# A change to a kernel

A Trainium2 kernel in Tile for eight cores. Each change is traced through the code before it is run; then its result is given, and at the end why.

## The reference

~~~python
import numpy as np
import jax
import jax.numpy as jnp
def _softmax(x, axis=-1):
    return jax.nn.softmax(x, axis=axis)
def _gelu(x):
    return jax.nn.gelu(x, approximate=True)
def _silu(x):
    return jax.nn.silu(x)
def _sigmoid(x):
    return jax.nn.sigmoid(x)
def _layernorm(x, axis=-1, eps=1e-05):
    m = jnp.mean(x, axis=axis, keepdims=True)
    v = jnp.var(x, axis=axis, keepdims=True)
    return (x - m) / jnp.sqrt(v + eps)
def _scatter_add(tgt, idx, src, axis=0):
    return tgt.at[idx].add(src)
def _segment_sum(src, seg, n):
    return jax.ops.segment_sum(src, seg, n)
kernel_name = 'mk_seq_postln_d1_jaxref_r8_d1ba2f'
def setup_float32(seed: int=0):
    np.random.seed(seed)
    _w = jnp.asarray
    def _L0_attn_setup():
        import jax, jax.numpy as jnp
        import numpy as np
        HIDDEN = 512
        NUM_HEADS = 32
        HEAD_DIM = HIDDEN // NUM_HEADS
        def _fp8_roundtrip(x):
            return x.astype(jnp.float8_e4m3fn).astype(jnp.float32)
        key = jax.random.key(0)
        ks = jax.random.split(key, 10)
        B, S = (2, 512)
        hidden_states = jax.random.normal(ks[0], (B, S, HIDDEN), dtype=jnp.float32)
        scale = 0.02
        def lin(kw, kb):
            w = jax.random.normal(kw, (HIDDEN, HIDDEN), dtype=jnp.float32) * scale
            b = jax.random.normal(kb, (HIDDEN,), dtype=jnp.float32) * scale
            return (w, b)
        wq, bq = lin(ks[1], ks[2])
        wk, bk = lin(ks[3], ks[4])
        wv, bv = lin(ks[5], ks[6])
        wl, bl = lin(ks[7], ks[8])
        wq, bq = (_fp8_roundtrip(wq), _fp8_roundtrip(bq))
        wk, bk = (_fp8_roundtrip(wk), _fp8_roundtrip(bk))
        wv, bv = (_fp8_roundtrip(wv), _fp8_roundtrip(bv))
        return {'hidden_states': hidden_states, 'wq': wq, 'bq': bq, 'wk': wk, 'bk': bk, 'wv': wv, 'bv': bv, 'wl': wl, 'bl': bl}
    _L0_attn_in = _L0_attn_setup()
    def _L0_ffn_setup():
        import jax, jax.numpy as jnp
        import numpy as np
        import math
        B, S, IN, OUT = (4, 256, 512, 512)
        E, R, K = (8, 64, 128)
        SCALE = 64.0 / 64.0
        MULTIPLIER = 1.0
        key = jax.random.key(0)
        ks = jax.random.split(key, 6)
        return {'x': jax.random.normal(ks[0], (B, S, IN), jnp.float32), 'W_org': jax.random.normal(ks[1], (OUT, IN), jnp.float32) * 0.02, 'lora_down': jax.random.normal(ks[2], (E, IN, R), jnp.float32) * 0.02, 'lora_up': jax.random.normal(ks[3], (E, R, OUT), jnp.float32) * 0.02, 'lora_keys': jax.random.normal(ks[4], (E, K), jnp.float32), 'Wq': jax.random.normal(ks[5], (K, IN), jnp.float32) * 0.02}
    _L0_ffn_in = _L0_ffn_setup()
    _d = {'L0_attn_hidden_states': _L0_attn_in['hidden_states'], 'L0_attn_wq': _L0_attn_in['wq'], 'L0_attn_bq': _L0_attn_in['bq'], 'L0_attn_wk': _L0_attn_in['wk'], 'L0_attn_bk': _L0_attn_in['bk'], 'L0_attn_wv': _L0_attn_in['wv'], 'L0_attn_bv': _L0_attn_in['bv'], 'L0_attn_wl': _L0_attn_in['wl'], 'L0_attn_bl': _L0_attn_in['bl'], 'L0_ffn_W_org': _L0_ffn_in['W_org'], 'L0_ffn_lora_down': _L0_ffn_in['lora_down'], 'L0_ffn_lora_up': _L0_ffn_in['lora_up'], 'L0_ffn_lora_keys': _L0_ffn_in['lora_keys'], 'L0_ffn_Wq': _L0_ffn_in['Wq']}
    _x0 = _d['L0_attn_hidden_states']
    _d['L0_attn_hidden_states'] = jax.random.normal(jax.random.fold_in(jax.random.key(0), 1), (4, 256, 512), dtype=_x0.dtype)
    del _x0
    return _d
def reference_float32(L0_attn_hidden_states, L0_attn_wq, L0_attn_bq, L0_attn_wk, L0_attn_bk, L0_attn_wv, L0_attn_bv, L0_attn_wl, L0_attn_bl, L0_ffn_W_org, L0_ffn_lora_down, L0_ffn_lora_up, L0_ffn_lora_keys, L0_ffn_Wq):
    def _L0_attn_ref(hidden_states, wq, bq, wk, bk, wv, bv, wl, bl):
        import jax, jax.numpy as jnp
        import numpy as np
        HIDDEN = 512
        NUM_HEADS = 32
        HEAD_DIM = HIDDEN // NUM_HEADS
        def _fp8_roundtrip(x):
            return x.astype(jnp.float8_e4m3fn).astype(jnp.float32)
        B, S, E = hidden_states.shape
        H, D = (NUM_HEADS, HEAD_DIM)
        q = (hidden_states @ wq.T + bq).reshape(B, S, H, D)
        k = (hidden_states @ wk.T + bk).reshape(B, S, H, D)
        v = (hidden_states @ wv.T + bv).reshape(B, S, H, D)
        latent = hidden_states @ wl.T + bl
        scores = jnp.einsum('bshd,bstd->bsht', q, k) / np.sqrt(D).astype(np.float32)
        probs = jax.nn.softmax(scores, axis=-1)
        context = jnp.einsum('bsht,bstd->bshd', probs, v).reshape(B, S, E)
        return context
    def _L0_ffn_ref(x, W_org, lora_down, lora_up, lora_keys, Wq):
        import jax, jax.numpy as jnp
        import numpy as np
        import math
        B, S, IN, OUT = (4, 256, 512, 512)
        E, R, K = (8, 64, 128)
        SCALE = 64.0 / 64.0
        MULTIPLIER = 1.0
        base = jnp.einsum('bsi,oi->bso', x, W_org)
        q = jnp.einsum('bi,ki->bk', x.mean(axis=1), Wq)
        scores = jnp.einsum('bk,ek->be', q, lora_keys) / math.sqrt(K)
        coeffs = jax.nn.softmax(scores, axis=-1)
        h = jnp.einsum('bsi,eir->bser', x, lora_down)
        delta = jnp.einsum('be,bser,ero->bso', coeffs, h, lora_up)
        return base + delta * (SCALE * MULTIPLIER)
    x = L0_attn_hidden_states
    x = _layernorm(x + _L0_attn_ref(x, L0_attn_wq, L0_attn_bq, L0_attn_wk, L0_attn_bk, L0_attn_wv, L0_attn_bv, L0_attn_wl, L0_attn_bl), axis=-1)
    x = _layernorm(x + _L0_ffn_ref(x, L0_ffn_W_org, L0_ffn_lora_down, L0_ffn_lora_up, L0_ffn_lora_keys, L0_ffn_Wq), axis=-1)
    return x
_drawn_inputs = setup_float32
def setup_float32(seed=0):
    import zlib
    import numpy as np
    out = dict(_drawn_inputs(seed))
    spreads = {}
    factors = {'L0_attn_wq': 3.133,
     'L0_attn_bq': 8.0,
     'L0_attn_wk': 2.825,
     'L0_attn_bk': 8.0,
     'L0_attn_bv': 8.0,
     'L0_ffn_lora_keys': 8.0,
     'L0_ffn_Wq': 8.0}
    for name, (base, spread) in spreads.items():
        noise = np.random.default_rng([zlib.crc32(name.encode()), seed]).standard_normal(out[name].shape)
        drawn = base * np.exp(spread * noise) if base else spread * noise
        out[name] = jnp.asarray(drawn.astype(out[name].dtype))
    for name, factor in factors.items():
        out[name] = (out[name] * factor).astype(out[name].dtype)
    return out
def setup_inputs():
    return {k: jnp.asarray(v).astype(jnp.bfloat16) for k, v in setup_float32(0).items()}
def reference(**inputs):
    out = reference_float32(**{k: v.astype(jnp.float32) for k, v in inputs.items()})
    return jax.tree.map(lambda v: v.astype(jnp.bfloat16), out)
~~~

## The kernel

This version passes the check below.

~~~python
from contextlib import ExitStack
from itertools import product
import concourse.bass as bass
import concourse.tile as tile
from concourse import mybir
from concourse.libnrt import get_dma_mask_from_physical, logical_to_physical_core_id
from concourse.masks import make_identity
BF = mybir.dt.bfloat16
F32 = mybir.dt.float32
ACT = mybir.ActivationFunctionType
ALU = mybir.AluOpType
AX = mybir.AxisListType
ET = mybir.EngineType
MESH = ("core_a", "core_b")
EPS = 1e-5
def input_shard_spec():
    return {"L0_attn_hidden_states": (MESH, "hbm", None)}
def _route(arm, rank):
    node = arm.logical - arm.logical % 8 + rank
    phys = logical_to_physical_core_id(node)
    return phys % 8, arm.pa.rid, get_dma_mask_from_physical(arm.pa.phys, phys)
def kernel(tc: tile.TileContext, ins: dict, outs: list) -> None:
    nc = tc.nc
    x_d = ins["L0_attn_hidden_states"][:].flatten_outer_dims()
    w_d = ins["L0_attn_wq"][:].rearrange("(p c) i -> p c i", c=4)
    wo_d = ins["L0_ffn_W_org"][:]
    down_d = ins["L0_ffn_lora_down"][:]
    up_d = ins["L0_ffn_lora_up"][:]
    keys_d = ins["L0_ffn_lora_keys"][:]
    fq_d = ins["L0_ffn_Wq"][:]
    out_d = outs[0][:].flatten_outer_dims()
    with tc.sbuf_pool(name="sb", bufs=1) as sb, tc.psum_pool(name="ps", bufs=1) as psp:
        keep = [psp.tile([128, 512], F32, name="bank%d" % b) for b in range(4)]
        early = tc.psum_pool(name="early", bufs=1)
        pool = early.__enter__()
        bank = [pool.tile([128, 512], F32, name="early%d" % b)[:] for b in range(4)]
        bank += [b[:] for b in keep]
        half = [b.bitcast(BF) for b in bank]
        recv = sb.tile([128, 8], F32, name="recv")
        gath = [sb.tile([128, 512], BF, name="gath%d" % r) for r in range(8)]
        mine = sb.tile([128, 512], BF, name="mine")
        coll = tc.collective(
            replica_groups=[list(range(8))],
            shared_outs=[recv[:]] + [g[:] for g in gath[1:]],
            sems=8,
        )
        order = tc.manual_schedule(engines={ET.PE, ET.Activation, ET.DVE, ET.SP, ET.Pool})
        with order, ExitStack() as stack:
            x = sb.tile([128, 512], BF, name="x")
            w0 = sb.tile([128, 4, 512], BF, name="w0")
            wt = {j: sb.tile([128, 4, 512], BF, name="wt%d" % j) for j in (1, 2)}
            wz = sb.tile([128, 512], BF, name="wz")
            nc.vector.memset(wz[:], 0.0)
            bias = [sb.tile([128, 512], BF, name="bias%d" % j) for j in range(3)]
            for j in range(3):
                nc.vector.memset(bias[j][:], 0.0)
            center = sb.tile([128, 128], BF, name="center")
            nc.vector.memset(center[:], -1.0 / 512.0)
            ident = sb.tile([128, 128], BF, name="ident")
            make_identity(nc, ident[:])
            nc.sync.dma_start(out=x[:], in_=x_d)
            for c in (slice(0, 1), slice(1, 2), slice(2, 4)):
                nc.sync.dma_start(out=w0[:, c], in_=w_d[:, c])
            nc.scalar.preload_act_table_set("natural_log_exp_and_others")
            for j, c in enumerate("qkv"):
                nc.gpsimd.dma_start(out=bias[j][0:1, :], in_=ins["L0_attn_b" + c][:].unsqueeze(0))
            fq = sb.tile([128, 512], BF, name="fq")
            keys = sb.tile([8, 128], BF, name="keys")
            wo = sb.tile([128, 4, 512], BF, name="wo")
            down = sb.tile([128, 8, 4, 64], BF, name="down")
            up = sb.tile([128, 4, 512], BF, name="up")
            for j, c in ((1, "k"), (2, "v")):
                nc.sync.dma_start_transpose(out=wt[j][:], in_=ins["L0_attn_w" + c][:])
            for c in range(4):
                nc.sync.dma_start(out=wo[:, c], in_=wo_d[c * 128 : c * 128 + 128])
            nc.sync.dma_start(out=fq[:], in_=fq_d)
            nc.sync.dma_start(out=keys[:], in_=keys_d)
            for e in (slice(0, 4), slice(4, 8)):
                nc.sync.dma_start(
                    out=down[:, e].rearrange("p e c r -> p e (c r)"),
                    in_=down_d[e].rearrange("e (p c) r -> p e (c r)", c=4),
                )
            for c in (slice(0, 2), slice(2, 4)):
                nc.sync.dma_start(
                    out=up[:, c],
                    in_=up_d.rearrange("e r o -> (e r) o").rearrange("(c p) o -> p c o", p=128)[:, c],
                )
            eps = sb.tile([128, 1], F32, name="eps")
            nc.vector.memset(eps[:], EPS)
            V = sb.tile([128, 32, 19], BF, name="V")
            nc.vector.memset(V[:, :, 16:17], 1.0)
            pmask = sb.tile([128, 2], F32, name="pmask")
            nc.vector.tensor_reduce(
                out=pmask[:],
                in_=ident[:].rearrange("p (a par d) -> p par a d", par=2, d=16),
                axis=AX.XY,
                op=ALU.add,
            )
            def vcopy(out, in_):
                nc.vector.tensor_copy(out=out, in_=in_)
            def acopy(out, in_):
                nc.scalar.copy(out=out, in_=in_)
            def busy(b, n, cols=512):
                for _ in range(n):
                    nc.tensor.matmul(
                        bank[b][:, 0:cols], lhsT=wz[:, 0:128], rhs=wz[:, 0:cols],
                        start=True, stop=True,
                    )
            PS = {(0, 0): 4, (0, 1): 5, (1, 0): 6, (1, 1): 7, (2, 0): 0, (2, 1): 1}
            TB = {(0, 0): 0, (0, 1): 2, (1, 0): 0, (1, 1): 2, (2, 0): 0, (2, 1): 2}
            ps = {
                key: bank[b][:, 0:256].rearrange("p (c n) -> p c n", c=2) for key, b in PS.items()
            }
            def bias_mm(j, hf, start):
                nc.tensor.matmul(
                    ps[j, hf],
                    lhsT=ident[:, 0:1].to_broadcast([128, 128]),
                    rhs=bias[j][:].rearrange("p (q c) -> p c q", c=4)[:, hf * 2 : hf * 2 + 2],
                    start=start,
                    stop=not start,
                )
            busy(7, 32, 64)
            xT = sb.tile([128, 4, 128], BF, name="xT")
            xTj = sb.tile([128, 4, 128], BF, name="xTj")
            hx = [half[b][:, 0:512].rearrange("p (c n) -> p c n", c=4) for b in range(8)]
            for ic in range(4):
                nc.tensor.transpose(
                    hx[4 + ic // 2][:, ic % 2, :], x[:, ic * 128 : (ic + 1) * 128], ident[:]
                )
            vcopy(xT[:, 0:2], hx[4][:, 0:2])
            acopy(xT[:, 2:4], hx[5][:, 0:2])
            for ic in range(4):
                nc.gpsimd.tensor_copy(
                    out=xTj[:, ic].rearrange("p (j tb r) -> p j tb r", j=4, tb=4),
                    in_=xT[:, ic].rearrange("p (tb j r) -> p j tb r", tb=4, j=4),
                )
            wT = {}
            def trans_w(j, hf):
                for g in range(8):
                        k, ic = (g // 4, g % 4) if hf == 0 else (g % 2, g // 2)
                        hb = half[TB[j, hf] + ic // 2].rearrange("p (i k m) -> p i k m", i=4, k=2)
                        nc.tensor.transpose(
                            hb[:, ic % 2, k, :],
                            w0[:, hf * 2 + k, ic * 128 : (ic + 1) * 128],
                            ident[:],
                        )
                wT[j, hf] = sb.tile([128, 4, 2, 128], BF, name="wT%d%d" % (j, hf))
            def evac_w(j, hf, part, eng=None):
                b = TB[j, hf] + part
                (eng or (vcopy, acopy)[part])(
                    wT[j, hf][:, part * 2 : part * 2 + 2].rearrange("p i k m -> p (i k m)"),
                    half[b][:, 0:512],
                )
            hd = [sb.tile([128, 32, 16], BF, name="hd%d" % j) for j in range(2)]
            def proj_mm(j, hf, first=False, last=True, ics=range(4)):
                for ic in ics:
                    nc.tensor.matmul(
                        ps[j, hf],
                        lhsT=(xTj if j == 2 else xT)[:, ic, :],
                        rhs=wT[j, hf][:, ic] if j == 0 else wt[j][:, ic].rearrange(
                            "p (q c) -> p c q", c=4
                        )[:, hf * 2 : hf * 2 + 2],
                        start=first and ic == 0,
                        stop=last and ic == 3,
                    )
            def proj_hd(j, hf):
                if j < 2:
                    out = hd[j][:, :, hf * 8 : hf * 8 + 8].rearrange("p t (c q) -> p c q t", c=2)
                else:
                    out = V[:, :, 0:16].rearrange("p t (q c) -> p c q t", c=4)
                    out = out[:, hf * 2 : hf * 2 + 2]
                high = half[PS[j, hf]][:, 1:512:2]
                nc.vector.transpose(
                    out=out, in_=high.rearrange("p (c h q) -> p c q h", c=2, q=4)
                )
            def dT(j, jj, b, k):
                nc.tensor.transpose(
                    hx[b][:, k, :],
                    hd[j][:, jj * 8 : jj * 8 + 8, :].rearrange("p t d -> p (t d)"),
                    ident[:],
                )
            trans_w(0, 0)
            evac_w(0, 0, 0)
            evac_w(0, 0, 1)
            busy(7, 1, 256)
            busy(7, 1, 64)
            trans_w(0, 1)
            evac_w(0, 1, 0, acopy)
            evac_w(0, 1, 1, vcopy)
            proj_mm(0, 0, first=True, last=False)
            bias_mm(0, 0, False)
            proj_hd(0, 0)
            proj_mm(0, 1, first=True, last=False)
            bias_mm(0, 1, False)
            proj_hd(0, 1)
            bias_mm(1, 0, True)
            proj_mm(1, 0)
            proj_hd(1, 0)
            bias_mm(1, 1, True)
            proj_mm(1, 1)
            proj_hd(1, 1)
            qs = sb.tile([128, 4, 4, 2, 32], BF, name="qs")
            hq = [hx[4 + g][:, 0:2].rearrange("p j (tb h) -> p j tb h", tb=4) for g in range(2)]
            for jj in range(4):
                dT(0, jj, 4 + jj // 2, jj % 2)
            for e in range(2):
                nc.vector.tensor_scalar(
                    out=qs[:, 0:2, :, e], in0=hq[0], scalar1=pmask[:, e : e + 1], scalar2=None,
                    op0=ALU.mult,
                )
                nc.scalar.activation(
                    qs[:, 2:4, :, e], hq[1], ACT.Copy, scale=pmask[:, e : e + 1]
                )
            ks = sb.tile([128, 4, 128], BF, name="ks")
            bias_mm(2, 0, True)
            for jj in range(4):
                dT(1, jj, 6 + jj // 2, jj % 2)
            vcopy(ks[:, 0:2], hx[6][:, 0:2])
            acopy(ks[:, 2:4], hx[7][:, 0:2])
            proj_mm(2, 0)
            proj_hd(2, 0)
            vh = V[:, :, 0:16].rearrange("p t (q g c) -> p g t q c", g=2, c=2)
            vs = sb.tile([128, 32, 4], F32, name="vs")
            nc.gpsimd.tensor_tensor(out=vs[:], in0=vh[:, 0, :, :, 0], in1=vh[:, 0, :, :, 1], op=ALU.add)
            nc.gpsimd.tensor_tensor(
                out=vs[:, :, 0:2], in0=vs[:, :, 0:2], in1=vs[:, :, 2:4], op=ALU.add
            )
            nc.gpsimd.tensor_tensor(
                out=V[:, :, 17:18], in0=vs[:, :, 0:1], in1=vs[:, :, 1:2], op=ALU.add
            )
            skip = sb.tile([128, 512], BF, name="skip")
            xsum = sb.tile([128, 1], F32, name="xsum")
            nc.scalar.activation(skip[:], x[:], ACT.Copy, accum_out=xsum[:])
            raws = sb.tile([128, 3, 33], BF, name="raws")
            rinv = sb.tile([128, 33], BF, name="rinv")
            nc.gpsimd.memset(raws[:, :, 32:33], 0.0)
            nc.gpsimd.memset(rinv[:, 32:33], 1.0)
            nc.gpsimd.tensor_copy(out=raws[:, 1, 32:33], in_=xsum[:])
            S = [bank[4 + rg] for rg in range(4)]
            for rg2, j, tb, rg1 in product(range(2), range(4), range(4), range(2)):
                rg = rg2 * 2 + rg1
                p, c = tb % 2 * 64, tb // 2 * 128 + j * 32
                nc.tensor.matmul(
                    S[rg][p : p + 64, c : c + 32],
                    lhsT=qs[rg * 32 : rg * 32 + 32, j, tb],
                    rhs=ks[rg * 32 : rg * 32 + 32, j, tb * 32 : tb * 32 + 32],
                    start=j == 0 and tb < 2,
                    stop=False,
                    skip_group_check=True,
                )
            nm = sb.tile([128, 4, 8], BF, name="nm")
            P = [sb.tile([128, 2, 128], BF, name="P%d" % rg) for rg in range(4)]
            PT = sb.tile([128, 4, 2, 128], BF, name="PT")
            def neg_max(rg):
                nc.vector.tensor_reduce(
                    out=nm[:, rg, :],
                    in_=S[rg][:, 0:256].rearrange("p (s t) -> p s t", t=32),
                    axis=AX.X,
                    op=ALU.max,
                    negate=True,
                )
            def sub_max(rg, act=True):
                nc.tensor.matmul(
                    S[rg][:, 0:256],
                    lhsT=ident[:],
                    rhs=nm[:, rg, :].unsqueeze(2).to_broadcast([128, 8, 32]),
                    start=False,
                    stop=True,
                    skip_group_check=True,
                )
                if act:
                    exp_p(rg)
            def exp_p(rg):
                nc.scalar.activation(
                    P[rg][:].rearrange("p b m -> p (b m)"), S[rg][:, 0:256], ACT.Exp, scale=0.25
                )
            def trans_p(rg):
                for e in range(2):
                    nc.tensor.transpose(hx[4 + rg][:, e, :], P[rg][:, e, :], ident[:])
            def context(rg):
                for e in range(2):
                    for tb in range(4):
                        for j in range(4):
                            a = rg * 2 + e
                            nc.tensor.matmul(
                                O[tb * 32 : tb * 32 + 32, j, a * 64 : a * 64 + 19],
                                lhsT=PT[j * 32 : j * 32 + 32, rg, tb // 2].rearrange(
                                    "p (g h) -> p g h", g=4
                                )[:, tb % 2 * 2 + e],
                                rhs=V[j * 32 : j * 32 + 32, tb * 8 + a, :],
                                start=True,
                                stop=True,
                            )
            bias_mm(2, 1, True)
            proj_mm(2, 1, ics=range(2))
            for rg in range(4):
                neg_max(rg)
                sub_max(rg)
                if rg < 2:
                    proj_mm(2, 1, ics=(rg + 2,))
            trans_p(0)
            trans_p(1)
            proj_hd(2, 1)
            with nc.allow_low_precision(reason="sums of eight bfloat16 values"):
                nc.vector.tensor_reduce(
                    out=V[:, :, 18:19], in_=vh[:, 1], axis=AX.XY, op=ALU.add
                )
            early.__exit__(None, None, None)
            mid = tc.psum_pool(name="mid", bufs=1)
            O = mid.__enter__().tile([128, 4, 512], F32, name="O")
            vcopy(PT[:, 0], hx[4][:, 0:2])
            trans_p(2)
            vcopy(PT[:, 1], hx[5][:, 0:2])
            acopy(PT[:, 2], hx[6][:, 0:2])
            trans_p(3)
            vcopy(PT[:, 3], hx[7][:, 0:2])
            for rg in range(4):
                context(rg)
            cc = stack.enter_context(coll)
            sem_x, sem_g = cc.sems[0], cc.sems
            kps = bank[5][:, 256:272]
            for k in range(4):
                nc.tensor.matmul(
                    kps[:, k * 4 : k * 4 + 4],
                    lhsT=keys[:],
                    rhs=ident[0:8, (k // 2 + k) % 2 : 8 : 2],
                    start=True,
                    stop=True,
                )
            keysT = sb.tile([128, 2, 2, 4], BF, name="keysT")
            nc.scalar.activation(
                keysT[:].rearrange("p k m c -> p (k m c)"), kps, ACT.Copy,
                scale=128.0**-0.5 / 256.0,
            )
            oh = [slice(0, 256), slice(256, 512)]
            Y = [keep[2 + hf][:, 0:256] for hf in range(2)]
            def trans_wo(c):
                b, col = WO[c]
                for oc in range(4):
                    nc.tensor.transpose(
                        half[b][:, col + oc * 128 : col + oc * 128 + 128], wo[:, oc, c::4], ident[:]
                    )
            def evac_wo(c, copy):
                b, col = WO[c]
                copy(woT[:, c], half[b][:, col : col + 512])
            WO = {0: (4, 0), 1: (4, 512), 2: (5, 0), 3: (0, 0)}
            for hf in range(2):
                nc.tensor.matmul(
                    Y[hf], lhsT=ident[:], rhs=x[:, oh[hf]], start=True, stop=False
                )
            woT = sb.tile([128, 4, 512], BF, name="woT")
            gps = keep[1][:, 320:384].rearrange("p (c e) -> p c e", c=4)
            gT = sb.tile([128, 4, 16], BF, name="gT")
            for c in range(4):
                nc.tensor.matmul(
                    gps[:, c, :],
                    lhsT=fq[:, c::4],
                    rhs=keysT[:].rearrange("p k m c -> p (k m c)"),
                    start=True,
                    stop=True,
                )
            acopy(gT[:], gps)
            trans_wo(0)
            trans_wo(1)
            evac_wo(0, acopy)
            evac_wo(1, acopy)
            high = O[:].rearrange("p j (a d) -> p (j a) d", d=64).bitcast(BF)[:, :, 1:38:2]
            raw = sb.tile([128, 16, 32], BF, name="raw")
            for ds in (slice(16, 19), slice(0, 8), slice(8, 16)):
                nc.vector.transpose(
                    out=raws[:, :, 0:32] if ds.start == 16 else raw[:, ds],
                    in_=high[:, :, ds].rearrange("p a d -> p d a"),
                )
                if ds.start == 0:
                    with nc.allow_low_precision(reason="the context is rounded to bfloat16"):
                        nc.vector.reciprocal(rinv[:, 0:32], raws[:, 0, 0:32])
            mid.__exit__(None, None, None)
            ctx = sb.tile([128, 32, 16], BF, name="ctx")
            late = tc.psum_pool(name="late", bufs=1)
            pool = late.__enter__()
            bank = [pool.tile([128, 512], F32, name="late%d" % b)[:] for b in range(4)]
            bank += [b[:] for b in keep]
            half = [b.bitcast(BF) for b in bank]
            hx = [h[:, 0:512].rearrange("p (c n) -> p c n", c=4) for h in half]
            gcp = keep[1][:, 400:464].rearrange("p (c e) -> p c e", c=4)
            gc = sb.tile([128, 4, 16], BF, name="gc")
            st = sb.tile([128, 2, 6], F32, name="sta")
            YT = [bank[2 + q][:, 0:256].rearrange("p (c n) -> p c n", c=2) for q in range(2)]
            nc.tensor.matmul(gcp, lhsT=ident[:], rhs=gT[:], start=True, stop=False)
            for c in range(4):
                nc.tensor.matmul(
                    gcp,
                    lhsT=center[:],
                    rhs=gT[:, c : c + 1, :].to_broadcast([128, 4, 16]),
                    start=False,
                    stop=c == 3,
                )
            def normalize(engine, ds, hf):
                hs = slice(hf * 16, hf * 16 + 16)
                engine.tensor_tensor(
                    out=ctx[:, hs, ds].rearrange("p h d -> p d h"),
                    in0=raw[:, ds, hs],
                    in1=rinv[:, hs].unsqueeze(1).to_broadcast([128, ds.stop - ds.start, 16]),
                    op=ALU.mult,
                )
            def y_mm(hf):
                nc.tensor.matmul(
                    Y[hf], lhsT=ident[:], rhs=ctx[:].rearrange("p h d -> p (h d)")[:, oh[hf]], start=False, stop=True
                )
            def yt_mm(c, res):
                src = x[:] if res else ctx[:].rearrange("p h d -> p (h d)")
                nc.tensor.matmul(
                    YT[c // 2][:, c % 2], lhsT=src[:, c::4], rhs=ident[:],
                    start=res and c % 2 == 0, stop=False, skip_group_check=True,
                )
            yt_mm(0, True)
            yt_mm(1, True)
            yt_mm(2, True)
            normalize(nc.gpsimd, slice(0, 4), 0)
            normalize(nc.vector, slice(4, 16), 0)
            y_mm(0)
            normalize(nc.gpsimd, slice(0, 4), 1)
            normalize(nc.vector, slice(4, 16), 1)
            yt_mm(3, True)
            y_mm(1)
            negm = sb.tile([128, 1], BF, name="negm")
            negj = sb.tile([128, 2, 33], F32, name="negj")
            with nc.allow_low_precision(reason="the mean enters a bfloat16 matmul"):
                nc.vector.tensor_tensor_reduce(
                    out=negj[:],
                    in0=raws[:, 1:3],
                    in1=rinv[:].unsqueeze(1).to_broadcast([128, 2, 33]),
                    scale=-1.0 / 512.0,
                    scalar=0.0,
                    op0=ALU.mult,
                    op1=ALU.add,
                    accum_out=negm[:],
                )
            ycT = sb.tile([128, 4, 128], BF, name="ycT")
            for q in range(2):
                yt_mm(q * 2, False)
                yt_mm(q * 2 + 1, False)
                nc.tensor.matmul(
                    YT[q],
                    lhsT=negm[:].to_broadcast([128, 128]),
                    rhs=ident[:].unsqueeze(1).to_broadcast([128, 2, 128]),
                    start=False,
                    stop=True,
                    skip_group_check=True,
                )
            acopy(gc[:], gcp)
            acopy(ycT[:, 0:2], YT[0])
            acopy(ycT[:, 2:4], YT[1])
            trans_wo(2)
            trans_wo(3)
            for hf in range(2):
                nc.vector.bn_stats(out=st[:, hf, :], in_=keep[2 + hf][:, 0:256])
            mv = sb.tile([128, 2], F32, name="mva")
            nc.vector.bn_aggr(out=mv[:], in_=st[:])
            lv = sb.tile([128, 2], F32, name="lv")
            r = sb.tile([128, 1], BF, name="r")
            nc.scalar.activation(lv[:, 0:1], mv[:, 1:2], ACT.Ln, bias=eps[:])
            nc.scalar.activation(r[:], lv[:, 0:1], ACT.Exp, scale=-0.5)
            yg = bank[0][:, 256:272]
            ygs = sb.tile([128, 16], BF, name="ygs")
            sc = bank[1][:, 256:272]
            part = sb.tile([128, 8], F32, name="part")
            h = sb.tile([128, 512], BF, name="h")
            def down_mm(hf, ics):
                for ic in ics:
                    nc.tensor.matmul(
                        bank[2 + hf][:, 0:256].rearrange("p (e r) -> p e r", e=4),
                        lhsT=ycT[:, ic, :],
                        rhs=down[:, hf * 4 : hf * 4 + 4, ic, :],
                        start=ic == 0,
                        stop=ic == 3,
                    )
                if ic == 3:
                    acopy(h[:, hf * 256 : hf * 256 + 256], bank[2 + hf][:, 0:256])
            for c in range(4):
                nc.tensor.matmul(yg, lhsT=ycT[:, c], rhs=gc[:, c], start=c == 0, stop=c == 3)
            vcopy(ygs[:], yg)
            down_mm(0, range(3))
            nc.tensor.matmul(
                sc, lhsT=r[:].to_broadcast([128, 128]), rhs=ygs[:], start=True, stop=True
            )
            down_mm(0, (3,))
            down_mm(1, range(4))
            evac_wo(2, vcopy)
            vcopy(part[0:64, :], sc[0:64, 0:8])
            acopy(part[64:128, :], sc[64:128, 8:16])
            eps2 = sb.tile([128, 1], F32, name="eps2")
            nc.vector.tensor_scalar(
                out=eps2[:], in0=mv[:, 1:2], scalar1=EPS, scalar2=EPS, op0=ALU.add, op1=ALU.mult
            )
            evac_wo(3, vcopy)
            n_x = None
            for arm in tc.SwitchCoreId([ET.Pool], n=128):
                pid, rid, mask = _route(arm, (arm.logical % 8) ^ 1)
                mask &= -mask
                n_x = bin(mask).count("1")
                cc.remote_dma(
                    recv[:], part[:], remote_sem=sem_x, pid=pid, routing_id=rid, dma_engine_mask=mask
                )
            cc.wait_inc(sem_x, n_x, acquire=[recv[:]])
            tot = sb.tile([128, 8], F32, name="tot")
            gm = sb.tile([128, 1], F32, name="gm")
            nc.vector.tensor_tensor_reduce(
                out=tot[:], in0=part[:], in1=recv[:], scale=-1.0, scalar=3.0e38,
                op0=ALU.add, op1=ALU.min, accum_out=gm[:],
            )
            ge = sb.tile([128, 8], F32, name="ge")
            gs = sb.tile([128, 1], F32, name="gs")
            nc.scalar.activation(ge[:], tot[:], ACT.Exp, bias=gm[:], scale=-1.0, accum_out=gs[:])
            hb = [hx[b][:, 0, :] for b in (4, 5, 0, 1)]
            def base_mm(ic, hf):
                nc.tensor.matmul(
                    Y[hf],
                    lhsT=ycT[:, ic, :],
                    rhs=woT[:, ic, oh[hf]],
                    start=False,
                    stop=False,
                    skip_group_check=True,
                )
            def trans_h(c):
                nc.tensor.transpose(hb[c], h[:, c * 128 : c * 128 + 128], ident[:])
            base_mm(0, 0)
            base_mm(0, 1)
            trans_h(0)
            trans_h(1)
            base_mm(1, 0)
            base_mm(1, 1)
            trans_h(2)
            trans_h(3)
            base_mm(2, 0)
            base_mm(3, 0)
            base_mm(2, 1)
            base_mm(3, 1)
            cf = sb.tile([128, 4], F32, name="cf")
            nc.vector.reciprocal(gs[:], gs[:])
            nc.scalar.activation(cf[:], ge[:, 0:4], ACT.Copy, scale=gs[:])
            hT = [sb.tile([128, 128], BF, name="hT%d" % c) for c in range(4)]
            for c in (0, 2):
                nc.vector.tensor_scalar(
                    out=hT[c][:],
                    in0=hb[c],
                    scalar1=ge[:, c : c + 1],
                    scalar2=gs[:],
                    op0=ALU.mult,
                    op1=ALU.mult,
                )
                nc.scalar.activation(
                    hT[c + 1][:], hb[c + 1], ACT.Copy, scale=cf[:, c + 1 : c + 2]
                )
            st2 = sb.tile([128, 2, 6], F32, name="stb")
            def up_mm(c, hf):
                nc.tensor.matmul(
                    Y[hf],
                    lhsT=hT[c][:],
                    rhs=up[:, c, oh[hf]],
                    start=False,
                    stop=c == 3,
                    skip_group_check=True,
                )
            for c, hf in ((0, 0), (0, 1), (1, 0), (2, 0), (3, 0), (1, 1), (2, 1), (3, 1)):
                up_mm(c, hf)
            ubf = sb.tile([128, 512], BF, name="ubf")
            for hf in range(2):
                nc.vector.bn_stats(out=st2[:, hf, :], in_=keep[2 + hf][:, 0:256])
            acopy(ubf[:, oh[0]], Y[0])
            mv2 = sb.tile([128, 2], F32, name="mvb")
            nc.vector.bn_aggr(out=mv2[:], in_=st2[:])
            r2 = sb.tile([128, 1], F32, name="r2")
            vcopy(ubf[:, oh[1]], Y[1])
            nc.scalar.activation(lv[:, 1:2], mv2[:, 1:2], ACT.Ln, bias=eps2[:])
            nc.scalar.activation(r2[:], lv[:, 1:2], ACT.Exp, scale=-0.5)
            nc.vector.tensor_scalar(
                out=mine[:],
                in0=ubf[:],
                scalar1=mv2[:, 0:1],
                scalar2=r2[:],
                op0=ALU.subtract,
                op1=ALU.mult,
            )
            for arm in tc.SwitchCoreId([ET.Pool, ET.SP, ET.Activation], n=128):
                rk = arm.logical % 8
                if rk:
                    if rk % 2 == 0:
                        nc.gpsimd.tensor_copy(out=mine[0:1, 0:1], in_=mine[0:1, 0:1])
                    pid, rid, mask = _route(arm, 0)
                    cc.remote_dma(
                        gath[rk][:], mine[:], remote_sem=sem_g[rk], pid=pid, routing_id=rid,
                        dma_engine_mask=mask,
                    )
                else:
                    nc.sync.dma_start(out=out_d[0:128, :], in_=mine[:])
                    for k, s in enumerate((1, 3, 5, 4, 7, 2, 6)):
                        src = logical_to_physical_core_id(arm.logical + s)
                        n = bin(get_dma_mask_from_physical(src, arm.pa.phys)).count("1")
                        cc.wait_inc(sem_g[s], n, acquire=[gath[s][:]])
                        q = nc.scalar if k in (1, 3) else nc.sync
                        q.dma_start(out=out_d[s * 128 : (s + 1) * 128, :], in_=gath[s][:])
            late.__exit__(None, None, None)
~~~

## The check

Each version is built for the chip and then run in the instruction-level simulator with its race detector on. The run must end, and the outputs must be finite and agree with the reference within bounds. A version can fail by a data race, a semaphore race, a deadlock, NaN or inf, wrong values, a read of memory that it has not written, or a refusal by the build. The simulator fills memory that was never written with NaN and refuses most reads of bytes that still belong to an earlier tile. Tile gives a tile its slot at its first write; tiles of one tag take their slots in the order in which the code first writes them, while other ready work may be reordered; a deadlock over slots is found when the kernel is built. The race detector takes semaphore waits and drains, with what follows from them, as order. Queue order serves between TensorE's matmuls and transposes, except in the row-tile case below; on another engine it does not order a compute instruction's write after an earlier compute instruction's read, whatever the distance. It also counts as data races, when nothing orders them, two engines on one PSUM bank and 32-partition quadrant, reads included; two matmuls from different row tiles of one tiling mode into one bank and quadrant; and two Pool instructions in which different Q7 cores both read or both write the same 16 partitions, the cores being counted from each operand's start partition. A wait on an engine's compute instruction covers its earlier compute instructions. Most reads of SBUF or PSUM bytes last written under another tensor's name are refused, padding included.

## Change 1, to the kernel above

~~~diff
--- before.py
+++ after.py
@@ -37,11 +37,12 @@
         bank += [b[:] for b in keep]
         half = [b.bitcast(BF) for b in bank]
         recv = sb.tile([128, 8], F32, name="recv")
-        gath = [sb.tile([128, 512], BF, name="gath%d" % r) for r in range(8)]
-        mine = sb.tile([128, 512], BF, name="mine")
+        raw_half = [sb.tile([128, 256], BF, name="rawhalf%d" % r) for r in range(8)]
+        gath = [sb.tile([128, 516], BF, name="gath%d" % r) for r in range(8)]
+        mine = gath[0]
         coll = tc.collective(
             replica_groups=[list(range(8))],
-            shared_outs=[recv[:]] + [g[:] for g in gath[1:]],
+            shared_outs=[recv[:]] + [g[:] for g in gath[1:] + raw_half[1:]],
             sems=8,
         )
         order = tc.manual_schedule(engines={ET.PE, ET.Activation, ET.DVE, ET.SP, ET.Pool})
@@ -484,11 +485,11 @@
             nc.tensor.matmul(
                 sc, lhsT=r[:].to_broadcast([128, 128]), rhs=ygs[:], start=True, stop=True
             )
+            evac_wo(2, vcopy)
+            vcopy(part[0:64, :], sc[0:64, 0:8])
+            vcopy(part[64:128, :], sc[64:128, 8:16])
             down_mm(0, (3,))
             down_mm(1, range(4))
-            evac_wo(2, vcopy)
-            vcopy(part[0:64, :], sc[0:64, 0:8])
-            acopy(part[64:128, :], sc[64:128, 8:16])
             eps2 = sb.tile([128, 1], F32, name="eps2")
             nc.vector.tensor_scalar(
                 out=eps2[:], in0=mv[:, 1:2], scalar1=EPS, scalar2=EPS, op0=ALU.add, op1=ALU.mult
@@ -564,40 +565,45 @@
                 )
             for c, hf in ((0, 0), (0, 1), (1, 0), (2, 0), (3, 0), (1, 1), (2, 1), (3, 1)):
                 up_mm(c, hf)
-            ubf = sb.tile([128, 512], BF, name="ubf")
+            ubf = sb.tile([128, 256], BF, name="ubf")
             for hf in range(2):
                 nc.vector.bn_stats(out=st2[:, hf, :], in_=keep[2 + hf][:, 0:256])
-            acopy(ubf[:, oh[0]], Y[0])
+            acopy(raw_half[0][:], Y[0])
+            def send(dst, src, rk, arm):
+                pid, rid, mask = _route(arm, 0)
+                cc.remote_dma(
+                    dst, src, remote_sem=sem_g[rk], pid=pid, routing_id=rid, dma_engine_mask=mask
+                )
+            for arm in tc.SwitchCoreId([ET.Pool], n=128):
+                rk = arm.logical % 8
+                if rk:
+                    send(raw_half[rk][:], raw_half[0][:], rk, arm)
             mv2 = sb.tile([128, 2], F32, name="mvb")
             nc.vector.bn_aggr(out=mv2[:], in_=st2[:])
-            r2 = sb.tile([128, 1], F32, name="r2")
-            vcopy(ubf[:, oh[1]], Y[1])
+            stat = [g[:, 512:516].bitcast(F32) for g in gath]
+            vcopy(ubf[:], Y[1])
+            vcopy(stat[0][:, 0:1], mv2[:, 0:1])
             nc.scalar.activation(lv[:, 1:2], mv2[:, 1:2], ACT.Ln, bias=eps2[:])
-            nc.scalar.activation(r2[:], lv[:, 1:2], ACT.Exp, scale=-0.5)
-            nc.vector.tensor_scalar(
-                out=mine[:],
-                in0=ubf[:],
-                scalar1=mv2[:, 0:1],
-                scalar2=r2[:],
-                op0=ALU.subtract,
-                op1=ALU.mult,
-            )
-            for arm in tc.SwitchCoreId([ET.Pool, ET.SP, ET.Activation], n=128):
+            nc.scalar.activation(stat[0][:, 1:2], lv[:, 1:2], ACT.Exp, scale=-0.5)
+            def scale_half(rk, out, in_):
+                nc.vector.tensor_scalar(
+                    out=out, in0=in_, scalar1=stat[rk][:, 0:1], scalar2=stat[rk][:, 1:2],
+                    op0=ALU.subtract, op1=ALU.mult,
+                )
+            scale_half(0, mine[:, oh[1]], ubf[:])
+            for arm in tc.SwitchCoreId([ET.Pool, ET.SP, ET.Activation, ET.DVE], n=128):
                 rk = arm.logical % 8
                 if rk:
                     if rk % 2 == 0:
-                        nc.gpsimd.tensor_copy(out=mine[0:1, 0:1], in_=mine[0:1, 0:1])
-                    pid, rid, mask = _route(arm, 0)
-                    cc.remote_dma(
-                        gath[rk][:], mine[:], remote_sem=sem_g[rk], pid=pid, routing_id=rid,
-                        dma_engine_mask=mask,
-                    )
+                        nc.gpsimd.tensor_copy(out=mine[0:1, 256:257], in_=mine[0:1, 256:257])
+                    send(gath[rk][:, 256:516], mine[:, 256:516], rk, arm)
                 else:
-                    nc.sync.dma_start(out=out_d[0:128, :], in_=mine[:])
-                    for k, s in enumerate((1, 3, 5, 4, 7, 2, 6)):
-                        src = logical_to_physical_core_id(arm.logical + s)
-                        n = bin(get_dma_mask_from_physical(src, arm.pa.phys)).count("1")
-                        cc.wait_inc(sem_g[s], n, acquire=[gath[s][:]])
-                        q = nc.scalar if k in (1, 3) else nc.sync
-                        q.dma_start(out=out_d[s * 128 : (s + 1) * 128, :], in_=gath[s][:])
+                    for k, s in enumerate((0, 1, 3, 5, 4, 7, 2, 6)):
+                        if s:
+                            src = logical_to_physical_core_id(arm.logical + s)
+                            n = bin(get_dma_mask_from_physical(src, arm.pa.phys)).count("1")
+                            cc.wait_inc(sem_g[s], 2 * n, acquire=[gath[s][:], raw_half[s][:]])
+                        scale_half(s, gath[s][:, oh[0]], raw_half[s][:])
+                        q = nc.scalar if k in (2, 4) else nc.sync
+                        q.dma_start(out=out_d[s * 128 : (s + 1) * 128, :], in_=gath[s][:, 0:512])
             late.__exit__(None, None, None)
~~~

### Trace

1. The hunks, in order.
 - Tiles: adds `raw_half` (8 × [128,256] bf16), widens `gath` to 516 columns, makes `mine` an alias of `gath[0]`, and adds `raw_half[1:]` to `shared_outs`.
 - Score evacuation: `evac_wo(2, vcopy)` and both `part` copies move ahead of the last `down_mm` calls. The upper `part` copy goes from ACT to DVE. PSUM bank indices 1, 2, 3 and 5 are near.
 - Tail: `Y[0]` goes to `raw_half[0]` and is sent early, unscaled. The second half and two fp32 statistics go in a second send on the same `sem_g[rk]`. Rank 0 waits for `2 * n`, scales the first halves on DVE, then stores. `SwitchCoreId` gains DVE.

2. Space and widths. `raw_half` adds 8 × 512 = 4096 bytes per partition and `gath` adds 8 × 8 = 64. The old `mine` (1024) and half of `ubf` (512) go away. Net growth is about 2.6 KiB, so no sum is needed. Every name is distinct and `raw_half` is not the existing `raw`. The old `gath[0]` had no reader or writer, so the alias takes nothing from anyone.

3. The statistics view. `g[:, 512:516].bitcast(F32)` turns four bf16 into two fp32. The offset is 1024 bytes, a multiple of 4, and the row is 1032 bytes = 258 fp32, so partition steps stay whole. `scalar1` and `scalar2` are [128,1] fp32 operands of one dtype, as VectorE requires of two pointer scalars. All operands of `scale_half` begin at partition 0 and the one tensor input is in SBUF. Legal.

4. Moved score block. Is `sc` written before it is read? The matmul into `sc` is issued just above `evac_wo(2, vcopy)`. `sc` is `bank[1][:, 256:272]`; `trans_wo(2)` wrote `half[5]`, which is `keep[1]`, earlier. Both `part` copies are now on DVE, so the old pair of engines on that bank is gone. They write partitions 0–63 and 64–127, disjoint.

5. Could moving the `down_mm` calls after the copies put PE and a reader on one bank? `down_mm(0, (3,))` writes bank index 2 and `down_mm(1, ...)` index 3, with ACT reading them afterwards. DVE reads 5, then 1, and later 0 in `evac_wo(3, vcopy)`. The indices are different tiles. The next writers of 0, 1 and 5 are `trans_h(2)`, `trans_h(3)` and `trans_h(1)`, all later in program order than the evacuations, and tile dependencies hold them. The PE sequence itself is unchanged: `sc`, then `down_mm`.

6. Accumulation in the down projection. `down_mm(0, range(3))` starts at ic 0 and `(3,)` stops the group; the `sc` matmul between them starts a group in another bank, so its bit clearing cannot reach bank index 2.

7. First half of the output. `bn_stats` reads `keep[2]` and `keep[3]` on DVE, then `acopy(raw_half[0][:], Y[0])` reads `keep[2]` on ACT. Tile serializes engines on one bank, so this copy waits for the first `bn_stats`; the second is on another bank. `vcopy(ubf[:], Y[1])` follows on DVE and fills all 256 columns of the shortened tile.

8. First send. `send(raw_half[rk][:], raw_half[0][:], rk, arm)` runs for rk 1 to 7, on Pool. It reads bytes ACT has just written. No later line on ranks 1–7 writes `raw_half[0]`, so a slow DMA read meets no write. Rank 0 has an empty arm; the passing switch also leaves SP and ACT without work in nonzero arms, although how the builder treats an arm empty on all listed engines is not printed.

9. Second send. Are columns 256:516 all written? `scale_half(0, mine[:, oh[1]], ubf[:])` writes 256:512, `vcopy(stat[0][:, 0:1], mv2[:, 0:1])` writes 512:514 and the Exp activation writes 514:516. The unwritten columns 0:256 on nonzero ranks are excluded from the send. The even-rank Pool copy moved from column 0 to column 256, so it reads a written element rather than NaN. It acts on one partition, in place, and the DMA follows it through the tile dependency.

10. Semaphores, by hand. Take rank 1: first send adds n to `sem_g[1]` on rank 0, second adds n; nothing else adds to it. Rank 0's only wait on it is `cc.wait_inc(sem_g[s], 2 * n, ...)`. Can the second send's early increments stand in for the first's? The Trainium skill on DMA warns of exactly this where two DMAs in flight share a semaphore and a wait asks for one share. Here the wait asks for the whole sum, so value 2n needs every increment of both. Middle trip, s = 4, and last, s = 6, are alike. Semaphore index 0 is `sem_x`, and rk = 0 never calls `send`.

11. Does n agree at both ends? Sender uses `get_dma_mask_from_physical(arm.pa.phys, phys)` with rank 0 as destination; receiver uses `get_dma_mask_from_physical(src, arm.pa.phys)`. Same pair, same count, and both sends use the unreduced mask.

12. Rank 0's loop. Trip 0, s = 0: no wait; DVE reads `raw_half[0]` and `stat[0]`, writes `gath[0][:, 0:256]`, and SP stores columns 0:512, whose second half came from step 9. Trip 1, s = 1: the acquire names both `gath[1][:]` and `raw_half[1][:]`, so DVE's reads and its write to columns 0:256 come after it. Remote writes cover only 256:516 of `gath[1]`, disjoint from DVE's. The store depends on the DVE write and the acquire. Trip 2, s = 3, and trip 4, s = 5 at k = 3 aside, the queue choice `k in (2, 4)` picks s = 3 and s = 4 for ACT. (k = 2 is s = 3, k = 3 is s = 5, k = 4 is s = 4: same sources as before the index shift.) Trip 7 stores s = 6.

13. Deadlock? Senders wait on nothing from rank 0 after the exchange of `part`. On rank 0 the chain is acquire, DVE, store queue, with no edge back. DVE issues instructions in the arm and is now listed in the switch; ACT and SP were listed already.

14. Values. Each first half is rounded to bf16 as `ubf` was, then scaled by its own sender's mean and inverse deviation, carried as fp32. Same arithmetic as `mv2` and `r2`. No leftover reader of `r2` remains.

15. Weighing. No certain fault was met. The riskiest access is DVE's read of `raw_half[s]` and `stat[s]` after two transfers sharing a semaphore, closed by `2 * n` with both tiles in `acquire`. Residual doubt lies in unprinted handling of two remote transfers on one semaphore and of DVE inside the switch. The forecast is a pass.

Verdict before the run: it passes the check (chance of passing: 77 in 100).

### Result

The version produced NaN or inf.

~~~text
concourse.bass_interp.WorkerFailure: Worker process crashed during simulation: 3 (exit code 1), 5 (exit code 1)
Worker 3 raised bass_rust.NonfiniteError: gath0_120 has 1 nonfinite elements, 0.0030048076923076925%
(The other workers' errors are in this exception's `raised`, and on stderr.)
~~~

## Why change 1 failed

Another version passed the same check. Against the failing version:

~~~diff
--- before.py
+++ after.py
@@ -596,7 +596,7 @@
                 if rk:
                     if rk % 2 == 0:
                         nc.gpsimd.tensor_copy(out=mine[0:1, 256:257], in_=mine[0:1, 256:257])
-                    send(gath[rk][:, 256:516], mine[:, 256:516], rk, arm)
+                    send(gath[rk][:, 256:516].bitcast(F32), mine[:, 256:516].bitcast(F32), rk, arm)
                 else:
                     for k, s in enumerate((0, 1, 3, 5, 4, 7, 2, 6)):
                         if s:
~~~

The rule is read from the message's element count and from the repair: the simulator tests what the send touches for finiteness in the dtype of its operand. `gath0_120` is the sender's `gath[0]`, alias `mine`. One element at 0.0030048 % makes 33280 elements, 128 × 260, which is exactly `mine[:, 256:516]` in the second `send`, viewed as bf16.

The last four columns are not bf16 data. `stat = [g[:, 512:516].bitcast(F32) for g in gath]` puts two fp32 numbers there, the mean and the Exp result, so two of the four 16-bit pieces are low fraction bits. Such a piece reads as inf or NaN when its eight exponent bits are all ones, about one pattern in 256. A core sends 128 × 2 = 256 low pieces, so about one hit per core is expected. The column is not named. A bad high piece would make its fp32 value nonfinite, and the repaired run passes with those values and with finite outputs, so a low piece is left.

The repair adds `.bitcast(F32)` to both operands: 130 fp32 elements over the same 520 bytes per partition. Each statistic is then judged whole. The bytes moved do not change, so this silences the check.

The Trainium skill on DMA calls the default operation a memcpy, and both dtypes agree, so nothing is cast. On a chip the bits would arrive intact: only the checker objects.

The trace in hindsight. Step 9 stopped short. It asked "Are columns 256:516 all written?" and closed on the writers of 512:514 and 514:516, without asking how the send's dtype reads those bytes. Step 3 had accepted the fp32 view as "Legal" for `scale_half` only; no step compared it with the bf16 view in `send(gath[rk][:, 256:516], mine[:, 256:516], rk, arm)`. The declaration `sb.tile([128, 516], BF, ...)` beside `bitcast(F32)`, with a check that fails by NaN or inf, was reason to compare the two views. Counting 256 low halves at one in 256 on each of seven senders would have made a hit very probable.

Step 12 garbles one trip: s = 5 is trip 3, and trip 4 is s = 4; its queue conclusion (ACT takes s = 3 and s = 4) stands. Step 10's count of `2 * n` is kept by the passing version. Step 15's residual doubts fell on the semaphore and the switch, not on the dtype.

To carry over. When a change packs fp32 values into a bf16 tile through `bitcast`, check the dtype under which every later operand, remote sends included, views those bytes: half of an fp32 number can read as NaN or inf to the simulator even though a copy leaves its bits intact.
